# A change to a kernel

A Trainium2 kernel in Tile for eight cores. Each change is traced through the code before it is run; then its result is given, and at the end why.

## The reference

~~~python
import numpy as np
import jax
import jax.numpy as jnp
def _softmax(x, axis=-1):
    return jax.nn.softmax(x, axis=axis)
def _gelu(x):
    return jax.nn.gelu(x, approximate=True)
def _silu(x):
    return jax.nn.silu(x)
def _sigmoid(x):
    return jax.nn.sigmoid(x)
def _layernorm(x, axis=-1, eps=1e-05):
    m = jnp.mean(x, axis=axis, keepdims=True)
    v = jnp.var(x, axis=axis, keepdims=True)
    return (x - m) / jnp.sqrt(v + eps)
def _scatter_add(tgt, idx, src, axis=0):
    return tgt.at[idx].add(src)
def _segment_sum(src, seg, n):
    return jax.ops.segment_sum(src, seg, n)
kernel_name = 'mk_cond_resid_d1_seqx_r4_a0b8fd'
def setup_float32(seed: int=0):
    np.random.seed(seed)
    _w = jnp.asarray
    def _rec_inputs():
        import jax
        import jax.numpy as jnp
        _rk = jax.random.key(0)
        x = -0.000125 + 0.9999 * jax.random.normal(jax.random.fold_in(_rk, 1), (32, 256, 256), jnp.float32)
        _lenS = 256 - jax.random.randint(jax.random.fold_in(_rk, 7), (32,), 0, max(1, 256 // 4) + 1, jnp.int32)
        _lenS2 = 256 - jax.random.randint(jax.random.fold_in(_rk, 8), (32,), 0, max(1, 256 // 4) + 1, jnp.int32)
        cond_1024 = -0.00493535 + 1.00056 * jax.random.normal(jax.random.fold_in(_rk, 11), (32, 256), jnp.float32)
        return (x, cond_1024)
    x, cond_1024 = _rec_inputs()
    def _L0_cond_setup():
        import jax, jax.numpy as jnp
        import numpy as np
        import math
        N, T, D, H = (64, 128, 256, 256)
        key = jax.random.key(0)
        k1, k2, k3, k4 = jax.random.split(key, 4)
        x = jax.random.normal(k1, (N, T, D), dtype=jnp.float32)
        h0 = jax.random.normal(k2, (N, H), dtype=jnp.float32)
        Wx = jax.random.normal(k3, (D, 4 * H), dtype=jnp.float32) / math.sqrt(D)
        Wh = jax.random.normal(k4, (H, 4 * H), dtype=jnp.float32) / math.sqrt(H)
        b = jnp.zeros((4 * H,), dtype=jnp.float32)
        return {'x': x, 'h0': h0, 'Wx': Wx, 'Wh': Wh, 'b': b}
    _L0_cond_all = _L0_cond_setup()
    _L0_cond_in = {k: v for k, v in _L0_cond_all.items() if k in ('Wx', 'Wh', 'b')}
    del _L0_cond_all
    return {'x': x, 'cond_1024': cond_1024, 'L0_cond_Wx': _L0_cond_in['Wx'], 'L0_cond_Wh': _L0_cond_in['Wh'], 'L0_cond_b': _L0_cond_in['b']}
def reference_float32(x, cond_1024, L0_cond_Wx, L0_cond_Wh, L0_cond_b):
    import jax
    import jax.numpy as jnp
    def _L0_cond_ref(x, h0, Wx, Wh, b):
        import jax, jax.numpy as jnp
        import numpy as np
        import math
        N, T, D, H = (64, 128, 256, 256)
        Hdim = h0.shape[1]
        xW = jnp.einsum('ntd,dg->ntg', x, Wx) + b
        def step(carry, xw_t):
            prev_h, prev_c = carry
            a = xw_t + prev_h @ Wh
            i = jax.nn.sigmoid(a[:, :Hdim])
            f = jax.nn.sigmoid(a[:, Hdim:2 * Hdim])
            o = jax.nn.sigmoid(a[:, 2 * Hdim:3 * Hdim])
            g = jnp.tanh(a[:, 3 * Hdim:])
            next_c = f * prev_c + i * g
            next_h = o * jnp.tanh(next_c)
            return ((next_h, next_c), next_h)
        c0 = jnp.zeros_like(h0)
        _, hs = jax.lax.scan(step, (h0, c0), jnp.swapaxes(xW, 0, 1))
        return jnp.swapaxes(hs, 0, 1)
    x = x + _L0_cond_ref(x, cond_1024, L0_cond_Wx, L0_cond_Wh, L0_cond_b)
    return x
_drawn_inputs = setup_float32
def setup_float32(seed=0):
    import zlib
    import numpy as np
    out = dict(_drawn_inputs(seed))
    spreads = {'L0_cond_b': (0.0, 0.1)}
    factors = {'cond_1024': 4.679}
    for name, (base, spread) in spreads.items():
        noise = np.random.default_rng([zlib.crc32(name.encode()), seed]).standard_normal(out[name].shape)
        drawn = base * np.exp(spread * noise) if base else spread * noise
        out[name] = jnp.asarray(drawn.astype(out[name].dtype))
    for name, factor in factors.items():
        out[name] = (out[name] * factor).astype(out[name].dtype)
    return out
def setup_inputs():
    return {k: jnp.asarray(v).astype(jnp.bfloat16) for k, v in setup_float32(0).items()}
def reference(**inputs):
    out = reference_float32(**{k: v.astype(jnp.float32) for k, v in inputs.items()})
    return jax.tree.map(lambda v: v.astype(jnp.bfloat16), out)
~~~

## The kernel

This version passes the check below.

~~~python
from concourse import mybir
import concourse.bass as bass
from concourse.kernels.custom_comms.operand import get_peer_info
from concourse.libnrt import PhysicalAddress
from concourse.replica_groups import logical_to_physical_core_id
BF = mybir.dt.bfloat16
F32 = mybir.dt.float32
ACT = mybir.ActivationFunctionType
ALU = mybir.AluOpType
ENG = mybir.EngineType
AX = mybir.AxisListType
T = 256
S, L, W = 17, 14, 20
Q = T - S * L
K = W + L
R = 4
KA, KB = W - 1, K - 1
TOLC, TOLH = 2.0 ** -8, 2.0 ** -5
DIRECT = 3
ONE = 4
NBK = -(-W // L)
B = S + NBK
XP = R * B
XB = XP - R
HC = R * S
GC = 2 * S
def input_shard_spec():
    return {
        "x": (("core_a", "core_b", "hbm"), None, None),
        "cond_1024": (("core_a", "core_b", "hbm"), None),
    }
def jof(kk):
    return (kk - W) % L
def bof(kk):
    return (kk - W) // L + NBK
def sof(kk):
    return max(0, -((kk - W + Q) // L))
CH = {"i": 0, "f": 2, "o": 4, "g": 6}
def kernel(tc, ins, outs):
    nc = tc.nc
    x, cond = ins["x"], ins["cond_1024"]
    wx_d, wh_d, b_d = ins["L0_cond_Wx"], ins["L0_cond_Wh"], ins["L0_cond_b"]
    out = outs[0]
    mm = nc.tensor.matmul
    act = nc.scalar.activation
    tt = nc.vector.tensor_tensor
    with (
        tc.sbuf_pool(name="const", bufs=1) as const,
        tc.sbuf_pool(name="work", bufs=2) as work,
        tc.psum_pool(name="psum", bufs=1) as psum,
    ):
        xsb = const.tile([XP, L, 256], BF, name="xsb")
        wx = const.tile([128, 2, 1024], BF, name="wx")
        wh = const.tile([128, 2, 1024], BF, name="wh")
        bia = const.tile([128, 128], BF, name="bia")
        nc.vector.memset(bia[:], 0.0)
        h0 = const.tile([R, 256], BF, name="h0")
        xo2 = const.tile([4 * Q, 256], BF, name="xo2")
        jps = [jof(kk) for kk in range(L)]
        j0 = jps[0]
        jv = NBK * L - Q
        xblk = x[:, T - (S + NBK - 1) * L:T, :].rearrange("w (b j) d -> w b j d", j=L)
        def load_x(a, b):
            nc.sync.dma_start(out=xsb[0:XB, a:b], in_=xblk[:, :, a:b])
        load_x(j0, j0 + 4)
        wxv = wx_d[:, :].rearrange("(k p) g -> p k g", p=128)
        whv = wh_d[:, :].rearrange("(k p) g -> p k g", p=128)
        def load_w(dst, src, c, n):
            w = slice(CH[c] * 128, (CH[c] + n) * 128)
            nc.sync.dma_start(out=dst[:, :, w], in_=src[:, :, w])
        load_w(wx, wxv, "i", 2)
        load_w(wx, wxv, "o", 4)
        nc.sync.dma_start(out=bia[0:8], in_=b_d[:].rearrange("(m p) -> m p", p=128))
        load_w(wx, wxv, "f", 2)
        for n in "figo":
            load_w(wh, whv, n, 2)
        nc.sync.dma_start(out=h0[:], in_=cond[:, :])
        load_x(j0 + 4, L)
        if j0 > 0:
            load_x(0, j0)
        nc.sync.dma_start(out=xo2[:], in_=x[:, 0:Q, :])
        zz = const.tile([128, 384], BF, name="zz")
        nc.vector.memset(zz[:], 0.0)
        warm = const.tile([128, 1], F32, name="warm")
        act(warm[:], zz[:, 0:1], ACT.Sigmoid)
        idt = const.tile([128, 128], BF, name="idt")
        nc.vector.memset(idt[:], 0.0)
        sel = const.tile([128, 8, HC], BF, name="sel")
        nc.vector.memset(sel[:], 0.0)
        nc.gpsimd.affine_select(
            out=idt[:], in_=idt[:], compare_op=ALU.not_equal, fill=1.0, base=0, pattern=[[-1, 128]], channel_multiplier=1,
        )
        nc.gpsimd.affine_select(
            out=sel[:], in_=sel[:], compare_op=ALU.not_equal, fill=1.0, base=0,
            pattern=[[-1, 8], [0, HC]], channel_multiplier=1,
        )
        hB = [const.tile([128, 2, R, S], BF, name=f"hst{u}") for u in range(2)]
        cA = const.tile([128, 2, R, S], F32, name="cA")
        hS = const.tile([128, 2, R, S], BF, name="hS")
        cS = const.tile([128, 2, R, S], F32, name="cS")
        hX = const.tile([128, 2, R, Q], BF, name="hX")
        selx = const.tile([XB, R, S], BF, name="selx")
        one = const.tile([128, 1], BF, name="one")
        good = const.tile([128, 2], BF, name="good")
        goods = const.tile([128, 8, 2], BF, name="goods")
        thr = const.tile([128, 2], F32, name="thr")
        dev = const.tile([128, 2], F32, name="dev")
        flag = const.tile([1, 1], mybir.dt.int32, name="flag")
        xT = const.tile([128, L, 2, R, B], BF, name="xT")
        xwA = const.tile([128, L, 8, R, B], BF, name="xw")
        bT = const.tile([128, 8, 1, 1], F32, name="bT")
        pieces = [(HC, j, 2) for j in range(0, L - ONE, 2)] + [(HC, j, 1) for j in range(L - ONE, L)] + [(Q * R, 0, 1)]
        NP = len(pieces) - 1
        osb = [const.tile([m, n, 256], BF, name=f"osb{u}") for u, (m, j, n) in enumerate(pieces)]
        every = [const.tile([m, 8, n, 256], BF, name=f"every{u}") for u, (m, j, n) in enumerate(pieces[:NP])]
        land = [const.tile([128, 8, R, n * 256], BF, name=f"land{n}") for n in (1, 2)]
        used = [0, 0]
        stage = []
        for m, j, n in pieces:
            stage.append(land[n - 1][used[n - 1]:used[n - 1] + m // R])
            used[n - 1] += m // R
        nc.vector.memset(cA[:], 0.0)
        nc.vector.memset(one[:], 1.0)
        bank = {n: psum.tile([128, 512], F32, name=f"b{n}") for n in ("f0", "f1", "i0", "i1", "g", "o")}
        pb = [psum.tile([128, 512], F32, name=f"bp{b}") for b in range(2)]
        tb = bank["o"][:, 2 * HC:2 * HC + 2 * XP]
        def gall(n, kk, g):
            if kk == 0 and g == 1 and n in "go":
                b = bank[{"g": "f0", "o": "i1"}[n]]
            else:
                b = bank[f"{n}{g if kk >= DIRECT else 0}"] if n in "fi" else bank[n]
            return b[:, 0:2 * HC].rearrange("p (m r s) -> p m r s", m=2, r=R)
        def gv(g, n, kk):
            return gall(n, kk, g)[:, :, 2 * g:2 * g + 2, sg(kk)]
        def sg(kk):
            return slice(sof(kk), S)
        def xs(kk):
            return slice(sof(kk) + bof(kk), S + bof(kk))
        px = [b[:, 0:4 * XP].rearrange("p (m r b) -> p m r b", m=4, r=R) for b in pb]
        def bs(kk):
            return slice(0 if jof(kk) >= jv else 1, B)
        def prep_mm(kk, ms):
            for m in ms:
                b = m // 4
                for k in range(2):
                    mm(px[b][:, m % 4, :, bs(kk)], wx[:, k, m * 128:(m + 1) * 128], xT[:, jof(kk), k, :, bs(kk)], start=(k == 0), stop=(k == 1))
        def prep_ev(kk, b, eng=None):
            c = bs(kk)
            dst = xwA[:, jof(kk), 4 * b:4 * b + 4, :, c]
            bb = bT[:, 4 * b:4 * b + 4].broadcast_to([128, 4, R, c.stop - c.start])
            if (eng or "av"[b]) == "a":
                t = work.tile([128, 4, R, B], F32, name="pe0")
                nc.scalar.copy(t[:, :, :, c], px[b][:, :, :, c])
                nc.gpsimd.tensor_tensor(out=dst, in0=t[:, :, :, c], in1=bb, op=ALU.add)
            else:
                tt(out=dst, in0=px[b][:, :, :, c], in1=bb, op=ALU.add)
        def transp(j, pt):
            pv = pt.rearrange("p (k r b) -> p k r b", k=2, r=R)
            for k in range(2):
                xk = xsb[:, j, k * 128:(k + 1) * 128]
                if j >= jv:
                    mm(pv[:, k, :, 0], xk, idt[0:XP, XB:XP], start=True, stop=True)
                mm(pv[:, k, :, 1:B], xk[0:XB], idt[0:XB, 0:XB].rearrange("p (r b) -> p r b", r=R), start=True, stop=True)
        def transp_ev(j, pt, eng):
            a = slice(0 if j >= jv else 1, B)
            src, dst = pt.rearrange("p (q b) -> p q b", b=B)[:, :, a], xT[:, j].rearrange("p k r b -> p (k r) b")[:, :, a]
            if eng == "v":
                nc.vector.tensor_copy(dst, src)
            else:
                nc.scalar.copy(dst, src)
        def dummy(n, dst):
            mm(dst[:, 0:n], zz[:, 0:128], zz[:, 0:n], start=True, stop=True)
        def inj(g, kk, names):
            for n in names:
                mm(gv(g, n, kk), idt[:], xwA[:, jof(kk), CH[n]:CH[n] + 2, 2 * g:2 * g + 2, xs(kk)], start=True, stop=False)
        def inj2x(kk, n):
            c, dst = CH[n], gall(n, kk, 0)[:, :, :, sg(kk)]
            for m in range(2):
                for k in range(2):
                    mm(dst[:, m], wx[:, k, (c + m) * 128:(c + m + 1) * 128], xT[:, jof(kk), k, :, xs(kk)], start=(m == 0 and k == 0), stop=False)
        def inj2b(kk, n):
            c, dst = CH[n], gall(n, kk, 0)[:, :, :, sg(kk)]
            sv = sel[:, c:c + 2, 0:R * (S - sof(kk))].rearrange("p c (r s) -> p c r s", r=R)
            mm(dst, bia[:], sv, start=False, stop=(kk == 0))
        def inj1(g, n):
            c, dst = CH[n], gv(g, n, 0)
            for m in range(2):
                for k in range(2):
                    mm(dst[:, m], wx[:, k, (c + m) * 128:(c + m + 1) * 128], xT[:, j0, k, 2 * g:2 * g + 2, xs(0)], start=(m == 0 and k == 0), stop=False)
            mm(dst, bia[:], sel[:, c:c + 2, 0:2 * (S - sof(0))].rearrange("p c (r s) -> p c r s", r=2), start=False, stop=True)
        def inj2(kk, n):
            inj2x(kk, n)
            inj2b(kk, n)
        def hb(kk):
            return hS if kk == KA else hB[kk % 2]
        def cb(kk):
            return cS if kk == KA else cA
        def hmm(g, kk, n):
            if kk == 0:
                return
            dst = gv(g, n, kk)
            for m in range(2):
                for k in range(2):
                    c0 = (CH[n] + m) * 128
                    mm(dst[:, m], wh[:, k, c0:c0 + 128], hb(kk - 1)[:, k, 2 * g:2 * g + 2, sg(kk)], start=False, stop=(k == 1 and m == 1))
        def hmm2(kk, n):
            dst = gall(n, kk, 0)[:, :, :, sg(kk)]
            for m in range(2):
                for k in range(2):
                    c0 = (CH[n] + m) * 128
                    mm(dst[:, m], wh[:, k, c0:c0 + 128], hb(kk - 1)[:, k, :, sg(kk)], start=False, stop=(k == 1 and m == 1))
        tmp = [dict(), dict()]
        def gate(g, kk, n):
            t = tmp[g][n] = work.tile([128, 2, 2, S], BF if n == "o" else F32, name=f"s{n}{g}")
            act(t[:, :, :, sg(kk)], gv(g, n, kk), ACT.Tanh if n == "g" else ACT.Sigmoid)
        def tanhc(g, kk):
            t = tmp[g]["t"] = work.tile([128, 2, 2, S], BF, name=f"th{g}")
            act(t[:, :, :, sg(kk)], cb(kk)[:, :, 2 * g:2 * g + 2, sg(kk)], ACT.Tanh)
        def fc(g, kk):
            if kk == 0:
                return
            t = tmp[g]["fc"] = work.tile([128, 2, 2, S], F32, name=f"fc{g}")
            tt(out=t[:, :, :, sg(kk)], in0=tmp[g]["f"][:, :, :, sg(kk)], in1=cb(kk - 1)[:, :, 2 * g:2 * g + 2, sg(kk)], op=ALU.mult)
        def ig(g, kk):
            t = tmp[g]["ig"] = work.tile([128, 2, 2, S], F32, name=f"ig{g}")
            tt(out=t[:, :, :, sg(kk)] if kk > 0 else cb(0)[:, :, 2 * g:2 * g + 2, sg(0)], in0=tmp[g]["i"][:, :, :, sg(kk)], in1=tmp[g]["g"][:, :, :, sg(kk)], op=ALU.mult)
        def cadd(g, kk):
            if kk == 0:
                return
            tt(out=cb(kk)[:, :, 2 * g:2 * g + 2, sg(kk)], in0=tmp[g]["fc"][:, :, :, sg(kk)], in1=tmp[g]["ig"][:, :, :, sg(kk)], op=ALU.add)
        def hout(g, kk):
            tt(out=hb(kk)[:, :, 2 * g:2 * g + 2, sg(kk)], in0=tmp[g]["o"][:, :, :, sg(kk)], in1=tmp[g]["t"][:, :, :, sg(kk)], op=ALU.mult)
        def flat(a):
            return a.rearrange("p r s -> p (r s)")
        def out_x(kk):
            mm(pb[kk % 2][0:HC, 0:256], flat(selx[:]), xsb[0:XB, jof(kk)], start=True, stop=False)
        def out_mm(kk):
            for k in range(2):
                mm(pb[kk % 2][0:HC, k * 128:(k + 1) * 128], flat(hB[kk % 2][:, k]), idt[:], start=False, stop=(k == 1))
        def out_ev(kk):
            j = jof(kk)
            u = j // 2 if j < L - ONE else (L - ONE) // 2 + j - (L - ONE)
            dst, src = osb[u][:, j - pieces[u][1]], pb[kk % 2][0:HC]
            nc.scalar.copy(dst, src[:, 0:256])
            return u if j - pieces[u][1] == pieces[u][2] - 1 else None
        def out_first():
            mm(pb[1][0:Q * R, 0:256], idt[0:Q * R, 0:Q * R], xo2[:], start=True, stop=False)
            for k in range(2):
                mm(pb[1][0:Q * R, k * 128:(k + 1) * 128], flat(hX[:, k]), idt[:], start=False, stop=(k == 1))
        def scale():
            for n, (b, tol) in enumerate(((cS, TOLC), (hS, TOLH))):
                nc.vector.tensor_reduce(out=thr[:, n:n + 1], in_=b[:].rearrange("p a r s -> p (a r) s"), op=ALU.max, axis=AX.XY, apply_absolute_value=True)
                nc.gpsimd.tensor_scalar(out=thr[:, n:n + 1], in0=thr[:, n:n + 1], scalar1=tol, scalar2=None, op0=ALU.mult)
        def check():
            ds = [const.tile([128, 2 * R, S - 1], F32, name=f"d{n}") for n in range(2)]
            for d, a, b in zip(ds, (cA, hB[KB % 2]), (cS, hS)):
                a, b = (t[:].rearrange("p a r s -> p (a r) s") for t in (a, b))
                tt(out=d[:], in0=a[:, :, 0:S - 1], in1=b[:, :, 1:S], op=ALU.subtract)
            for n in range(2):
                nc.vector.tensor_reduce(out=dev[:, n:n + 1], in_=ds[n][:], op=ALU.max, axis=AX.XY, apply_absolute_value=True)
            tt(out=good[:], in0=thr[:], in1=dev[:], op=ALU.is_ge)
        ov = out[:, Q:T, :].rearrange("(R w) (s j) d -> w s R j d", R=8, j=L)
        def store(u):
            m, j, n = pieces[u]
            ev = every[u][:].rearrange("(w s) R n d -> w s R (n d)", w=R)
            for w in range(R):
                nc.sync.dma_start(out=ov[w, :, :, j:j + n].rearrange("s R n d -> s R (n d)"), in_=ev[w])
        def send(col, u, rank, to):
            m, o = pieces[u][0] // R, osb[u][:].rearrange("p n d -> p (n d)")
            bits = [1 << b for b in range(16) if to.peer_dma_mask >> b & 1]
            col.remote_dma_fused([
                bass.RemoteDMATransfer(
                    dma_engine_mask=sum(bits[w::R]), srcs=[bass.Src(o[w * m:(w + 1) * m])],
                    dsts=[bass.Dst(stage[u][:, rank, w], rid=to.peer_routing_id, pnc=to.peer_pid, write_sem=col.sems[u].sem)])
                for w in range(R)
            ])
        def store_stage(u):
            m, j, n = pieces[u]
            if u == NP:
                dst = out[:, 0:Q, :].rearrange("b t d -> t b d")
            else:
                dst = out[:, Q:T, :].rearrange("b (s j) d -> b s j d", j=L)[:, :, j:j + n].rearrange("b s j d -> s b (j d)")
            nc.sync.dma_start(out=dst, in_=stage[u][:].rearrange("s R w e -> s (R w) e"))
        with (
            tc.collective(replica_groups=[list(range(8))], shared_outs=[t[:] for t in land] + [goods[:]], sems=NP + 2) as col,
            tc.manual_schedule(engines={ENG.PE, ENG.Activation, ENG.DVE, ENG.Pool}),
        ):
            nc.gpsimd.dma_start(out=xsb[XB:XP, jv:L], in_=x[:, 0:L - jv, :])
            for u in range(2):
                nc.vector.memset(hB[u][:], 0.0)
            for i in range(19):
                dummy(128, bank["f1"])
            for n, (b, e) in enumerate(zip(("f0", "i1"), "va")):
                transp(jps[n], bank[b][:, 0:2 * XP])
                transp_ev(jps[n], bank[b][:, 0:2 * XP], e)
            for i in range(4):
                dummy(128, bank["f1"])
            tc2, tc3 = (b[:, 4 * XP:6 * XP] for b in pb)
            hp = pb[1][:, 6 * XP:6 * XP + 2 * R].rearrange("p (k r) -> p k r", k=2)
            inj2x(0, "i")
            for i in range(4):
                dummy(128, bank["f1"])
            inj2b(0, "i")
            for g in range(2):
                inj1(g, "g")
            for g in range(2):
                gate(g, 0, "i")
                gate(g, 0, "g")
            for g in range(2):
                ig(g, 0)
            for g in range(2):
                inj1(g, "o")
            mm(pb[1][:, 0:8], bia[:], idt[:, 0:8], start=True, stop=True)
            transp(jps[2], tc3)
            transp(jps[3], tc2)
            for g in range(2):
                tanhc(g, 0)
            for g in range(2):
                gate(g, 0, "o")
            nc.vector.tensor_copy(bT[:, :, 0, 0], pb[1][:, 0:8])
            transp_ev(jps[2], tc3, "v")
            transp_ev(jps[3], tc2, "a")
            for g in range(2):
                hout(g, 0)
            for kk in range(1, DIRECT):
                for n in "fig":
                    inj2(kk, n)
                for n in "fig":
                    hmm2(kk, n)
                for g in range(2):
                    for n in "fig":
                        gate(g, kk, n)
                fc(0, kk)
                ig(0, kk)
                fc(1, kk)
                cadd(0, kk)
                ig(1, kk)
                cadd(1, kk)
                inj2(kk, "o")
                hmm2(kk, "o")
                for g in range(2):
                    gate(g, kk, "o")
                prep_mm(kk + 2, range(8))
                if kk == W - Q - 1:
                    for k in range(2):
                        mm(hp[:, k], h0[:, k * 128:(k + 1) * 128], idt[:R, :R], start=True, stop=True)
                pt = tc3 if kk == DIRECT - 1 else tc2
                transp(jps[kk + 3], pt)
                if kk == DIRECT - 1:
                    transp(jps[kk + 4], tb)
                tanhc(0, kk)
                transp_ev(jps[kk + 3], pt, "a")
                tanhc(1, kk)
                for g in range(2):
                    hout(g, kk)
                if kk == W - Q - 1:
                    nc.scalar.copy(hB[kk % 2][:, :, :, 0], hp)
                if kk < DIRECT - 1:
                    prep_ev(kk + 2, 0)
                    prep_ev(kk + 2, 1)
            def gates(g, kk):
                early = "fig" if g == 0 else "fi"
                if g == 0:
                    inj(g, kk, early)
                for n in "fig":
                    if n not in early:
                        inj(g, kk, n)
                    hmm(g, kk, n)
                    gate(g, kk, n)
                inj(g, kk, "o")
                hmm(g, kk, "o")
            for kk in range(DIRECT, K):
                pk = kk + 2 if DIRECT <= kk + 2 < L + DIRECT else None
                ek = kk + 1 if DIRECT <= kk + 1 < L + DIRECT else None
                ok = kk - 1 if kk - 1 >= W else None
                gates(0, kk)
                if ek is not None and kk > DIRECT:
                    prep_ev(ek, 1)
                if kk > DIRECT:
                    hout(1, kk - 1)
                fc(0, kk)
                ig(0, kk)
                cadd(0, kk)
                gate(0, kk, "o")
                if kk == DIRECT:
                    prep_ev(ek, 0)
                    prep_ev(ek, 1)
                if W - Q < kk <= W:
                    nc.scalar.copy(hX[:, :, :, kk - 1 - W + Q], hb(kk - 1)[:, :, :, 0])
                inj(1, kk, "fi")
                if pk is not None:
                    prep_mm(pk, range(6, 8))
                if kk + 3 < L:
                    transp_ev(jps[kk + 3], tb, "a")
                gates(1, kk)
                if ok is not None:
                    out_x(ok)
                    out_mm(ok)
                elif kk == W:
                    out_first()
                elif pk is None:
                    dummy(384, pb[0])
                fc(1, kk)
                ig(1, kk)
                tanhc(0, kk)
                hout(0, kk)
                gate(1, kk, "o")
                if pk is not None:
                    prep_mm(pk, range(4))
                    prep_ev(pk, 0)
                    prep_mm(pk, range(4, 6))
                if kk + 4 < L:
                    transp(jps[kk + 4], tb)
                cadd(1, kk)
                if kk == L:
                    nc.gpsimd.tensor_copy(selx[:], idt[0:XB, 0:XB].rearrange("p (r b) -> p r b", r=R)[:, :, NBK - 1:B - 1])
                if ok is not None:
                    out_ev(ok)
                elif kk == W:
                    nc.scalar.copy(osb[NP][:, 0], pb[1][0:Q * R, 0:256])
                tanhc(1, kk)
                if kk == KA + 2:
                    scale()
            hout(1, K - 1)
            out_x(K - 1)
            out_mm(K - 1)
            out_ev(K - 1)
            check()
            order = [NP, *range(NP)]
            for arm in tc.SwitchCoreId([ENG.Pool, ENG.SP]):
                node, rank = arm.node_id_4, arm.logical % 8
                phys = [logical_to_physical_core_id(arm.logical - rank + r, node) for r in range(8)]
                chip = [PhysicalAddress.from_phys(p, node_id=node) for p in phys]
                to = [get_peer_info(pa, chip[0]) for pa in chip]
                for u in order:
                    send(col, u, rank, to[rank])
                if rank == 0:
                    for u in order:
                        col.wait_inc(col.sems[u], sum(bin(t.peer_dma_mask).count("1") for t in to), acquire=[stage[u]])
                        store_stage(u)
            n = col.remote_dma_broadcast_einops(goods[:], good[:], remote_sem=col.sems[-1], repeat="R p f -> S p R f")
            col.wait_inc(col.sems[-1], n, acquire=[goods[:]])
            mm(pb[K % 2][0:1, 0:16], one[:], goods[:].rearrange("p R f -> p (R f)"), start=True, stop=True)
            with nc.allow_low_precision("a count up to 2048"):
                nc.vector.tensor_reduce(out=flag[:], in_=pb[K % 2][0:1, 0:16], op=ALU.add, axis=AX.X)
        ngood = nc.values_load(flag[0:1, 0:1], min_val=0, max_val=2048, skip_runtime_bounds_check_because="sum of 2048 zeros and ones")
        with tc.If(ngood < 2048):
            hE = hB[(K - 1) % 2]
            xj = const.tile([128, 2, 8, R, S], BF, name="xj")
            xoj = const.tile([XB, 2, 256], BF, name="xoj")
            osF = const.tile([HC, L, 256], BF, name="osF")
            with tc.For_i(0, S):
                hN = work.tile([128, 2, R, S], BF, name="hN")
                cN = work.tile([128, 2, R, S], F32, name="cN")
                nc.vector.tensor_copy(hN[:], hE[:])
                nc.vector.tensor_copy(cN[:], cA[:])
                nc.vector.tensor_copy(hE[:, :, :, 0], hS[:, :, :, 0])
                nc.vector.tensor_copy(cA[:, :, :, 0], cS[:, :, :, 0])
                for a in range(2):
                    nc.vector.tensor_copy(hE[:, a, :, 1:S], hN[:, a, :, 0:S - 1])
                    nc.vector.tensor_copy(cA[:, a, :, 1:S], cN[:, a, :, 0:S - 1])
                with tc.For_i(0, L // 2) as p:
                    for u in range(2):
                        nc.vector.tensor_copy(xj[:, u], xwA[:, bass.ds(p * 2 + u, 1), :, :, NBK:B].rearrange("p o m r s -> p (o m) r s"))
                    nc.vector.tensor_copy(xoj[:], xsb[0:XB, bass.ds(p * 2, 2)])
                    for u in range(2):
                        kk = W + u
                        po = pb[u][0:HC]
                        mm(po[:, 0:256], flat(selx[:]), xoj[:, u], start=True, stop=False)
                        fF = work.tile([128, 2, R, S], F32, name="fF")
                        iF = work.tile([128, 2, R, S], F32, name="iF")
                        gF = work.tile([128, 2, R, S], F32, name="gF")
                        oF = work.tile([128, 2, R, S], BF, name="oF")
                        tF = work.tile([128, 2, R, S], BF, name="tF")
                        for n, dst in (("f", fF), ("i", iF), ("g", gF), ("o", oF)):
                            b = bank[n + "0" if n in "fi" else n][:, 0:2 * HC].rearrange("p (m r s) -> p m r s", m=2, r=R)
                            c = CH[n]
                            mm(b, idt[:], xj[:, u, c:c + 2], start=True, stop=False)
                            for m in range(2):
                                for k in range(2):
                                    mm(b[:, m], wh[:, k, (c + m) * 128:(c + m + 1) * 128], hB[(kk - 1) % 2][:, k], start=False, stop=(k == 1 and m == 1))
                            act(dst[:], b, ACT.Tanh if n == "g" else ACT.Sigmoid)
                        tt(out=fF[:], in0=fF[:], in1=cA[:], op=ALU.mult)
                        tt(out=iF[:], in0=iF[:], in1=gF[:], op=ALU.mult)
                        tt(out=cA[:], in0=fF[:], in1=iF[:], op=ALU.add)
                        act(tF[:], cA[:], ACT.Tanh)
                        tt(out=hB[kk % 2][:], in0=oF[:], in1=tF[:], op=ALU.mult)
                        for k in range(2):
                            mm(po[:, k * 128:(k + 1) * 128], flat(hB[kk % 2][:, k]), idt[:], start=False, stop=(k == 1))
                        nc.scalar.copy(osF[:, bass.ds(p * 2 + u, 1)].rearrange("p o d -> p (o d)"), po[:, 0:256])
            with tc.collective(replica_groups=[list(range(8))], shared_outs=[e[:] for e in every[:NP]], sems=1) as col:
                n = sum(
                    col.remote_dma_broadcast_einops(
                        every[u][:].rearrange("p R n d -> p R (n d)"), osF[:, j:j + n].rearrange("p n d -> p (n d)"),
                        remote_sem=col.sems[0], repeat="R p f -> S p R f")
                    for u, (m, j, n) in enumerate(pieces[:NP])
                )
                col.wait_inc(col.sems[0], n, acquire=[e[:] for e in every[:NP]])
            for u in range(NP):
                store(u)
~~~

## The check

Each version is built for the chip and then run in the instruction-level simulator with its race detector on. The run must end, and the outputs must be finite and agree with the reference within bounds. A version can fail by a data race, a semaphore race, a deadlock, NaN or inf, wrong values, a read of memory that it has not written, or a refusal by the build. The simulator fills memory that was never written with NaN and refuses most reads of bytes that still belong to an earlier tile. Tile gives a tile its slot at its first write; tiles of one tag take their slots in the order in which the code first writes them, while other ready work may be reordered; a deadlock over slots is found when the kernel is built.

## Change 1, to the kernel above

~~~diff
--- before.py
+++ after.py
@@ -123,7 +123,7 @@
         nc.vector.memset(one[:], 1.0)
         bank = {n: psum.tile([128, 512], F32, name=f"b{n}") for n in ("f0", "f1", "i0", "i1", "g", "o")}
         pb = [psum.tile([128, 512], F32, name=f"bp{b}") for b in range(2)]
-        tb = bank["o"][:, 2 * HC:2 * HC + 2 * XP]
+        tb = pb[1][:, 4 * XP:6 * XP]
         def gall(n, kk, g):
             if kk == 0 and g == 1 and n in "go":
                 b = bank[{"g": "f0", "o": "i1"}[n]]
@@ -346,8 +346,6 @@
                         mm(hp[:, k], h0[:, k * 128:(k + 1) * 128], idt[:R, :R], start=True, stop=True)
                 pt = tc3 if kk == DIRECT - 1 else tc2
                 transp(jps[kk + 3], pt)
-                if kk == DIRECT - 1:
-                    transp(jps[kk + 4], tb)
                 tanhc(0, kk)
                 transp_ev(jps[kk + 3], pt, "a")
                 tanhc(1, kk)
@@ -388,11 +386,13 @@
                 if W - Q < kk <= W:
                     nc.scalar.copy(hX[:, :, :, kk - 1 - W + Q], hb(kk - 1)[:, :, :, 0])
                 inj(1, kk, "fi")
-                if pk is not None:
+                if pk is not None and kk > DIRECT:
                     prep_mm(pk, range(6, 8))
-                if kk + 3 < L:
+                if DIRECT < kk < L - 3:
                     transp_ev(jps[kk + 3], tb, "a")
                 gates(1, kk)
+                if kk == DIRECT:
+                    transp(jps[kk + 3], tc3)
                 if ok is not None:
                     out_x(ok)
                     out_mm(ok)
@@ -408,7 +408,9 @@
                 if pk is not None:
                     prep_mm(pk, range(4))
                     prep_ev(pk, 0)
-                    prep_mm(pk, range(4, 6))
+                    if kk == DIRECT:
+                        transp_ev(jps[kk + 3], tc3, "a")
+                    prep_mm(pk, range(4, 6 if kk > DIRECT else 8))
                 if kk + 4 < L:
                     transp(jps[kk + 4], tb)
                 cadd(1, kk)
~~~

### Trace

**1. Hunks in order.**
- `tb` moves from `bank["o"]` columns 136:288 to `pb[1][:, 4 * XP:6 * XP]`.
- The kk == DIRECT - 1 trip loses its `transp(jps[kk + 4], tb)`.
- `prep_mm(pk, range(6, 8))` is skipped at kk = 3. The early `transp_ev(..., tb, "a")` now runs for 3 < kk < 11. A `transp(jps[kk + 3], tc3)` follows `gates(1, kk)` at kk = 3.
- At kk = 3, `transp_ev(jps[kk + 3], tc3, "a")` follows `prep_ev(pk, 0)`, and the last `prep_mm` covers 4..7 instead of 4..5.

No semaphore, pool tag or shape changes. The PSUM banks touched are `bank["o"]` and `pb[1]`.

**2. Constants.** S=17, L=14, W=20, so Q=18, K=34, NBK=2, B=19, XP=76, XB=72, HC=68. `jof(0)` = (-20) mod 14 = 8, so jps = 8,9,10,11,12,13,0,1,...,7, and jv = 28-18 = 10.

`pb[1]` is 512 fp32 wide, one 2 KiB bank. `px[1]` takes columns 0:304, the new `tb` takes 304:456 and `hp` takes 456:464. `tb` does not meet `px[1]` or `hp`, and it is exactly `tc3`: `tc2, tc3 = (b[:, 4 * XP:6 * XP] for b in pb)`. The name `pb` is bound on the line before `tb`. The width 152 = 2·4·19 fits `rearrange("p (k r b) -> ...")`.

**3. Is each xT column transposed and copied before its first reader?** The direct trips do jps[4] (kk=1, tc2) and jps[5] (kk=2, tc3), each with a `transp_ev` in its own trip.

At kk=3, `transp(jps[6], tc3)` is followed by `transp_ev(jps[6], tc3, "a")`, then `transp(jps[7], tb)` under `if kk + 4 < L`. At kk=4 the guard `DIRECT < kk < L - 3` is 3 < 4 < 11, so jps[7] is copied, and `transp(jps[8], tb)` follows. At kk=9, jps[12] is copied and jps[13] transposed. At kk=10, jps[13] is copied and nothing more is transposed. Every one of jps[6..13] appears once on each side.

The readers are `prep_mm(kk + 2)`: step 5 at kk=3 reads jps[5], copied at kk=2. Step 6 at kk=4 reads jps[6], copied at kk=3. Step 7 at kk=5 reads jps[7], copied at kk=4. Steps 14 to 16 reuse jps[0..2]. Every reader follows its writer.

**4. Does the doubled name lose a column?** `tc3` and `tb` share bytes, so jps[7]'s matmuls overwrite jps[6]'s result at kk=3. Between them stands `transp_ev(jps[kk + 3], tc3, "a")`, written earlier. The two slices come from the same tile `pb[1]`, so Tile sees the write after the read and makes PE wait for the ScalarE copy.

Likewise jps[6]'s write follows the kk=2 copy of jps[5] out of tc3. At kk=4 `transp_ev(jps[7], tb, "a")` precedes `transp(jps[8], tb)`. Each hand-over has the copy between its two writes.

**5. Do the prep sums in pb[1] survive their new neighbours?** At kk=2, `prep_mm(4, range(8))` fills both px. At kk=3, `prep_ev(ek, 0)` and `prep_ev(ek, 1)` with ek=4 empty them before anything of step 5 is written. `prep_mm(5, range(4))` then fills px[0], `prep_ev(5, 0)` drains it, and `prep_mm(5, range(4, 8))` fills px[1]. So m = 4..7 are all written at kk=3: 6 and 7 are moved, not dropped.

At kk=4, `prep_ev(ek, 1)` with ek=5 reads px[1] before `prep_mm(6, range(6, 8))` rewrites two of its blocks. Then come m 0..3, `prep_ev(6, 0)` and m 4..5. At kk=5, step 6 is read with all eight blocks present. The last prep trip, kk=14 with pk=16, has the same shape and is drained at kk=15, where ek=16 < 17.

**6. Start flags now share this bank.** The Trainium skill's PSUM page says a first matmul clears the written bits, not the data, over the whole 2 KiB bank and the quadrants written. Could a transpose with `start=True` land inside an open sum in `pb[1]`?

`prep_mm` issues k=0 and k=1 of one m back to back, and the PE is a manually scheduled engine whose matmuls run in program order. No `transp` stands between the pair, so the k=1 matmul finds its bits set. `transp` itself uses `start=True, stop=True` everywhere and accumulates nothing.

After kk=3, px[1] is complete when `transp(jps[7], tb)` clears bits over it; the data stays readable until `prep_ev(5, 1)`. In reverse, `prep_mm(6, range(6, 8))` clears bits over tb before jps[7] is copied at kk=4, and only bits go. `out_first`, `out_x` and `out_mm` use pb from kk=20 on, after the last transpose at kk=9.

**7. Unwritten PSUM columns.** For j < jv, `transp` writes only `pv[:, k, :, 1:B]`, and `transp_ev` reads `slice(1, B)`. jps[6..13] are j = 0..7, all below 10, so column b=0 is not read. `bs(kk)` also starts at 1 for these j, which matches the prep reads. No unwritten element is read.

**8. Bank collisions and bank o.** PE writes tb while VectorE drains px[1] or ScalarE copies tb: the same bank, which the PSUM page counts as a collision if simultaneous. All go through the one tile `pb[1]`, and Tile serializes any same-bank pair of two engines within a tensor. This costs time, not ordering.

`bank["o"]` loses a writer and a reader. Its own groups open with `start=True` in `inj` or `inj2x`, so nothing in it depended on the transposes' bits.

**9. Can the new order lock up?** The moved PE work waits on earlier ScalarE or VectorE instructions. ScalarE at kk=3 runs `prep_ev(5, 0)`, the tc3 copy, then later `tanhc(1, 3)`. The copy waits for `transp(jps[6])`, issued earlier on PE, before `prep_mm(5, range(4))`. Then `transp(jps[7])` waits on that copy. Every edge points backward in the text, so no cycle forms. The tag "pe0" gets its tiles in the same order as before, with no new tile.

**10. Input data and operands.** jps[6] and jps[7] read xsb columns 0 and 1, loaded by `load_x(0, j0)` before the loop. ScalarE reading PSUM and writing bf16 to SBUF is legal, and the matmul operands keep their shapes.

**11. Weighing.** No place yields a fault. The riskiest new access is the reuse of tc3 as tb within kk=3, and `transp_ev(jps[kk + 3], tc3, "a")` standing before `transp(jps[kk + 4], tb)` closes it. Next is the sharing of `pb[1]` with px[1], closed by the adjacent k=0/k=1 pairs. The forecast is that the version passes.

Verdict before the run: it passes the check (chance of passing: 95 in 100).

### Result

The version passed the check.

## Why change 1 passed

A near version gave wrong values:

~~~text
AssertionError: relative error 7.619280e-02 > 2e-2
assert 0.07619279629427887 < 0.02
~~~

From that version to this one:

~~~diff
--- before.py
+++ after.py
@@ -347,6 +347,4 @@
                 pt = tc3 if kk == DIRECT - 1 else tc2
                 transp(jps[kk + 3], pt)
-                if kk == DIRECT - 1:
-                    transp(jps[kk + 4], tb)
                 tanhc(0, kk)
                 transp_ev(jps[kk + 3], pt, "a")
@@ -391,7 +389,9 @@
                 if pk is not None and kk > DIRECT:
                     prep_mm(pk, range(6, 8))
-                if kk + 3 < L:
+                if DIRECT < kk < L - 3:
                     transp_ev(jps[kk + 3], tb, "a")
                 gates(1, kk)
+                if kk == DIRECT:
+                    transp(jps[kk + 3], tc3)
                 if ok is not None:
                     out_x(ok)
@@ -409,4 +409,6 @@
                     prep_mm(pk, range(4))
                     prep_ev(pk, 0)
+                    if kk == DIRECT:
+                        transp_ev(jps[kk + 3], tc3, "a")
                     prep_mm(pk, range(4, 6 if kk > DIRECT else 8))
                 if kk + 4 < L:
~~~

The place most likely to break is the doubled name. The change makes `tb` the slice `pb[1][:, 4 * XP:6 * XP]`, which is what `tc3` already names: columns 304:456 of one bank. Each transpose result there must be copied out before the next one is written.

In the near version the kk = 2 trip ran `transp(jps[kk + 3], pt)` with `pt` being `tc3`, then `transp(jps[kk + 4], tb)`, and only then `transp_ev(jps[kk + 3], pt, "a")`. By program order the copy for jps[5] = 13 picked up the transpose of jps[6] = 0. Only the b = 0 columns, which the j = 0 transpose does not write, still held j = 13. These inputs are finite but wrong, and they feed steps 5, 19 and 33, which fits the relative error 7.619280e-02. The message names no buffer, but these lines are the whole difference.

This version drops that second transpose. At kk = 3 it writes jps[6] into `tc3`, copies it with `transp_ev(jps[kk + 3], tc3, "a")`, and only then runs `transp(jps[kk + 4], tb)` for jps[7]. From kk = 4 the early copy precedes each new transpose.

In the starting kernel `tb` lay in `bank["o"]`, so the two results had separate banks. The rule comes from the code: waits keep the written order and cannot restore overwritten data.

The trace in hindsight. Step 4 decided it: it noticed that `tc3` and `tb` share bytes and put a copy between each pair of writes. Step 3's list of which jps is transposed and copied in which trip supports it. Recounted: `tb` is columns 304:456, the early copy runs for kk = 4 to 10, and the last transpose is at kk = 9. Step 8's list of what opens the groups in `bank["o"]` is short: `inj1` at step 0 and the fallback's `mm(b, idt[:], ...)` open groups there too. Both set `start=True` on their first matmul, so its conclusion holds. The pass confirms the finite, matching outputs and the absence of a build-time deadlock in step 9. Whether the engines meet in the `pb[1]` bank on a chip (step 8) was not run; there the argument rests on Tile serializing two engines within one tensor.

To carry over. When a scratch name is moved onto bytes that another name already covers, list the writes and copies under both names in program order, and check that each result is copied out before the next write, above all in the trips where the two names meet.
